# A change to a kernel

A Trainium2 kernel in raw Bass for eight cores. Each change is traced through the code before it is run; then its result is given, and at the end why.

## The inputs

From the reference program:

~~~python
kernel_name = 'mk_hybrid_d1_jaxref_r8_25d5ce'
~~~

The reference program's inputs, by name, type and shape, before any split over the cores:

~~~text
L0_attn_a_x: float32 [2, 1024, 128]
L0_attn_a_w_qkv: float32 [8, 16, 48]
L0_attn_a_w_proj: float32 [8, 16, 16]
L0_attn_a_b_proj: float32 [128]
L0_attn_b_ln1_g: float32 [128]
L0_attn_b_ln1_b: float32 [128]
L0_attn_b_w_qkv: float32 [128, 384]
L0_attn_b_b_qkv: float32 [384]
L0_attn_b_w_out: float32 [128, 128]
L0_attn_b_b_out: float32 [128]
L0_attn_b_ln2_g: float32 [128]
L0_attn_b_ln2_b: float32 [128]
L0_attn_b_w1: float32 [128, 512]
L0_attn_b_b1: float32 [512]
L0_attn_b_w2: float32 [512, 128]
L0_attn_b_b2: float32 [128]
L0_ffn_router_w: float32 [8, 128]
L0_ffn_w1: float32 [8, 512, 128]
L0_ffn_b1: float32 [8, 512]
L0_ffn_w2: float32 [8, 128, 512]
L0_ffn_b2: float32 [8, 128]
~~~

## The kernel

This version passes the check below. Parts that the changes do not touch are left out, as marked.

~~~python
from contextlib import ExitStack
import numpy as np
import concourse.bass as bass
from concourse import mybir
F32 = mybir.dt.float32
F32R = mybir.dt.float32r
BF16 = mybir.dt.bfloat16
ALU = mybir.AluOpType
ACT = mybir.ActivationFunctionType
AX = mybir.AxisListType.X
P = 128
B, N, CORES = 2, 1024, 8
OWN = B * N // CORES
BK = 64
TQ = OWN + BK
NT = N // P
H, D = 16, 8
SCALE = float(D) ** -0.5
EPS = 1e-5
PAIRS, QUADS = H // 2, H // 4
E, FF = 8, 512
FC = FF // P
WINDOWS = OWN // BK
GROUPS, ROWS = 4, 32
ONES_HI, ONES_LO = 3 * D, 3 * D + 1
KT2 = NT // 2
OWN_AT = BK
COLS0 = ((0, OWN_AT, P), (1, OWN_AT + P, P), (2, 0, BK))
COLS1 = ((0, 0, P), (1, P, P))
FIRST = dict(ident=P, wk=P, wq=P, rows1=1, maskg=GROUPS, hmask=2, pad=1)
SECOND = dict(wv=P)
LATER = dict(wpa=P, bpa=P, rw=E, b1e=E * FC, colb=12, maskh=H, hm=2,
             wqkvb=3 * P, bvb=P, bob=P, b2b=P, wob=P, w1b=FF, w2b=FC * P)
# ... lines 34 to 80 stand in the diff
    return sum(x[0] == "max" for x in SLOTTED[:SLOTTED.index(("max", p, c)) + 1])
def offsets(sizes):
    at, found = 0, {}
    for name, n in sizes.items():
# ... lines 85 to 87 left out
def build(nc, dram, out):
    with ExitStack() as ctx:
        def sb(name, shape, dt=F32, stack=ctx):
            return stack.enter_context(nc.sbuf_tensor(name, shape, dt))
        sems = {}
        def S(name):
            if name not in sems:
                sems[name] = ctx.enter_context(nc.semaphore(name))
            return sems[name]
# ... lines 97 to 104 left out
        ident, wk, wq, rows1, maskg, hmask = (c1[k] for k in ("ident", "wk", "wq", "rows1", "maskg", "hmask"))
        wv = c4["wv"]
# ... lines 107 to 114 left out
        X = sb("X", [P, NT, P])
        XN = sb("XN", [P, NT, P])
        HN = sb("HN", [P, 3, P])
        rs = sb("rs", [P, 3, H])
        st = sb("st", [P, NT, 6])
        mv = sb("mv", [P, NT, 2])
        rstd = sb("rstd", [P, NT])
        rstd2 = sb("rstd2", [P, 3])
        mhalf = sb("mhalf", [P, NT])
# ... lines 124 to 127 left out
        warmth = sb("warmth", [P, 512], BF16)
        XT = sb("XT", [P, N])
        WR = [sb(f"WR{j}", [P, 2, FF]) for j in range(2)]
        WH = sb("WH", [P, E, 2, FF], F32R)
# ... lines 132 to 153 stand in the diff
            XH = sb("XH", [P, TQ], F32R, two)
            XL = sb("XL", [P, TQ], F32R, two)
            CB = sb("CB", [P, E, TQ], F32, two)
            L = sb("L", [P, 3, E], F32, two)
            beats = sb("beats", [P, 3, E, E], BF16, two)
            ties = sb("ties", [P, 3, E, E], BF16, two)
            rank = sb("rank", [P, 3, E], F32, two)
            lmax = sb("lmax", [P, 3], F32, two)
            apart = sb("apart", [P, 3], F32, two)
            ratios = sb("ratios", [P, 3], F32, two)
            comb = sb("comb", [P, 3, E], F32, two)
            cres = sb("cres", [P, 3, E], F32, two)
            combT = sb("combT", [E, TQ], F32, two)
            yw = [sb(f"yw{j}", [P, TQ], F32, two) for j in range(2)]
            acc = sb("acc", [P, TQ], F32, two)
            with ExitStack() as hidden:
                G = [sb(f"G{j}", [P, FC, TQ], F32, hidden) for j in range(2)]
                GH = [sb(f"GH{j}", [P, FC, TQ], F32R, hidden) for j in range(2)]
                GL = [sb(f"GL{j}", [P, FC, TQ], F32R, hidden) for j in range(2)]
            QF = sb("QF", [P, OWN], F32, two)
            QM = sb("QM", [P, WINDOWS, H, BK], F32, two)
            KT = sb("KT", [P, TQ], F32, two)
            Vb = sb("Vb", [P, WINDOWS, H, 32], F32, two)
            PB = [sb(f"PB{j}", [P, 4, P], F32, two) for j in range(4)]
            PT = [sb(f"PT{j}", [P, 4, P], F32, two) for j in range(4)]
            mxb = sb("mxb", [P, 4, PAIRS // 2], F32, two)
            OTb = sb("OTb", [P, 2, QUADS, P], F32, two)
# ... lines 181 to 187 stand in the diff
        block = ctx.enter_context(nc.Block())
        LATE_TURNS = 2 * WINDOWS - 2
        WITH_HALO, ALONE = ((0, P), (1, P), (2, BK)), ((0, P), (1, P))
        NORM_TILES = dict(na=tuple((t, P) for t in range(NT)), n0=WITH_HALO, nb=WITH_HALO,
# ... lines 192 to 203 left out
        def norm_apply(ve, tag, x, dst, i, rstd_count):
            t, n = NORM_TILES[tag][i]
            ve.wait_ge(S("norm_rstd"), rstd_count)
            nc.vector.tensor_scalar(dst[0:n, t, :], x[0:n, t, :], mv[0:n, t, 0:1], rstd[0:n, t:t + 1],
                                    ALU.subtract, ALU.mult).then_inc(S(f"{tag}_normed"), 1)
# ... lines 209 to 215 left out
        def copy_sums(act, tag, dst, done):
            for i, (t, n) in enumerate(NORM_TILES[tag]):
                act.wait_ge(S("norm_stats"), norm_at[tag] + i + 1)
                nc.scalar.activation(dst[0:n, t, :], sums(tag)(t, n), ACT.Copy).then_inc(S(done), 1)
        RSTD_AT = dict(na=0, n0=2, nb=3, nb2=5, n1=6)
        def norm_vector(ve, tag, x, dst, ready, copied):
# ... lines 222 to 228 left out
            for i in range(len(tiles)):
                ve.wait_ge(S(copied), i + 1)
                norm_apply(ve, tag, x, dst, i, RSTD_AT[tag] + 1)
        def norm_guard(ve, lo, hi, moments, to, scale, eps):
            ve.wait_ge(S("norm_moments"), moments)
            nc.vector.tensor_scalar(to[:, lo:hi], mv[:, lo:hi, 1], scale, eps, ALU.mult, ALU.add).then_inc(S("norm_guarded"), 1)
# ... lines 235 to 237 left out
        def keep_warm(n, bank=5):
            for _ in range(n):
                nc.tensor.matmul(ps[:, bank, :], warmth[:, 0:P], warmth[:, :], start=True, stop=True)
        def turn(pe, src, cols, bank, normed):
            for i, (t, at, n) in enumerate(cols):
                pe.wait_ge(S(normed), i + 1)
                last = nc.tensor.transpose(ps[:, bank, at:at + n], src[0:n, t, :], ident[0:n, 0:n])
# ... lines 245 to 249 left out
        class Mixture:
# ... lines 251 to 258 left out
            def tensor(self, pe):
                n, e0 = self.n, self.e0
                def up(e):
                    for f in range(FC):
# ... lines 263 to 265 left out
                        for k, (a, x) in enumerate(((WH, XH), (WL, XH), (WH, XL))):
                            if e == 0 and f == 0 and k == 2:
                                pe.wait_ge(self.sem("xl"), 1)
                            ins = nc.tensor.matmul(ps[:, UB[f], 0:n], a[:, e, 0, w], x[:, 0:n],
                                                   start=(k == 0), stop=(k == 2))
                        ins.then_inc(S("up_done"), 1)
                        if (e, f) == COMBINE_AT:
                            pe.wait_ge(self.sem("weights"), 1)
                            for t, at, k in self.cols:
                                last = nc.tensor.transpose(ps[0:E, TB, at:at + k], comb[0:k, t, :], ident[0:k, 0:k])
                            last.then_inc(self.sem("combT_full"), 1)
                def down(e):
# ... lines 278 to 285 left out
                    for half in range(2):
# ... lines 287 to 301 left out
                        for f in chunks:
                            ins = product(f, WH, GL, 2)
                    ins.then_inc(S("down_done"), 1)
                pe.wait_ge(S(self.residual), len(self.cols))
                for t, at, k in self.cols:
                    last = nc.tensor.transpose(ps[:, YB[0], at:at + k], X[0:k, t, :], ident[0:k, 0:k])
                last.then_inc(S("residual_turned"), 1)
                keep_warm(*self.warm)
                for i, (t, at, k) in enumerate(self.cols):
                    pe.wait_ge(S(self.normed), i + 1)
                    for bank in (CBB, TB):
                        last = nc.tensor.transpose(ps[:, bank, at:at + k], XN[0:k, t, :], ident[0:k, 0:k])
# ... lines 314 to 316 left out
                for t, at, k in self.cols:
                    last = nc.tensor.matmul(ps[0:k, CBB, t * E:(t + 1) * E], XT[:, at:at + k], rw, start=True, stop=True)
# ... lines 319 to 333 left out
                for t, at, k in self.cols:
                    nc.tensor.matmul(sums("nb")(t, k), yw[(E - 1) % 2][:, at:at + k], ident, start=False, stop=True,
                                     skip_group_check=True).then_inc(self.sem("y_turned"), 1)
# ... lines 337 to 411 left out
            def route(self, ve, first_half, second_half):
                done = self.sem("route")
                count = [0]
# ... lines 415 to 421 left out
                for t, _, k in self.cols:
                    ins = nc.vector.tensor_copy(L[0:k, t, :], ps[0:k, CBB, t * E:(t + 1) * E])
# ... lines 424 to 457 left out
                both = step(nc.vector.scalar_tensor_tensor(c, r, 0.0, c, ALU.is_equal, ALU.add))
# ... lines 459 to 462 left out
            def sync(self, sp):
# ... lines 464 to 467 left out
                sp.dma_start(CB[:, :, 0:self.n], combs.unsqueeze(0).broadcast_to([P, E, self.n])).then_inc(self.sem("cb_in"), 16)
# ... lines 469 to 482 left out
        def _(sp):
# ... lines 484 to 489 left out
            def weights_in(e):
                if e >= 2:
                    sp.wait_ge(S("w_low"), 4 * (e - 1))
# ... lines 493 to 506 left out
        def _(g):
# ... lines 508 to 513 left out
            def split_weights(first_chunk, last_chunk):
                for chunk in range(first_chunk, last_chunk):
                    e, i = chunk // 4, chunk % 4
                    if i == 0:
                        g.wait_ge(S(f"w_in{e % 2}"), 16 * (e // 2 + 1))
                    c = (slice(None), i // 2, slice(256 * (i % 2), 256 * (i % 2) + 256))
                    wh, wl, raw = WH[:, e][c], WL[:, e][c], WR[e % 2][c]
                    nc.gpsimd.tensor_copy(wh, raw).then_inc(S("w_high"), 1)
# ... lines 522 to 528 stand in the diff
                j, par = p % 2, p % 2
                heads = mp[:, j, :, :].rearrange("p t (g r) -> p t g r", g=GROUPS)[:, :, 2 * j:2 * j + 2, :]
                g.wait_ge(S("max_done"), max_number(p, 4))
                nc.gpsimd.tensor_scalar(ms[:, par, 2, :], hmask, mxh[:, par:par + 1], None, ALU.mult).then_inc(S("max_halo"), 1)
                g.wait_ge(S("max_own"), p + 1)
                g.wait_ge(S("max_halo"), p + 1)
                nc.gpsimd.tensor_copy(heads[:, :, :, ONES_HI], ms[:, par, :, :]).then_inc(S("max_high"), 1)
# ... lines 536 to 559 stand in the diff
            mix0.gpsimd(g)
            norm_power(g, 0, 3, RSTD_AT["nb"] + 1, rstd2)
            norm_power(g, 0, 3, RSTD_AT["nb"] + 2, rstd)
            g.wait_ge(S("later_in"), 16)
# ... lines 564 to 567 left out
            for w, h in ((1, slice(8, H)), (2, slice(0, H)), (3, slice(0, H))):
                nh = h.stop - h.start
                nc.gpsimd.tensor_tensor(QM[:, w, h, :], QF[:, w * BK:(w + 1) * BK].unsqueeze(1).broadcast_to([P, nh, BK]),
                                        maskh[:, h].unsqueeze(2).broadcast_to([P, nh, BK]), ALU.mult).then_inc(S("qm_late"), 1)
            g.wait_ge(S("hbv_set"), 1)
            g.wait_ge(S("vb_scaled"), 2)
            for w0, w1, bias in ((0, 1, hbv), (1, WINDOWS, bvb)):
                v = Vb[:, w0:w1, :, 0:D]
                nc.gpsimd.tensor_tensor(v, v, bias.rearrange("p (h d) -> p h d", h=H).unsqueeze(1)
                                        .broadcast_to([P, w1 - w0, H, D]), ALU.add).then_inc(S("vb_out"), 1)
            g.wait_ge(S("m0_x"), 2)
            g.wait_ge(S("norm_rstd"), RSTD_AT["nb"] + 2)
            for t, n in ALONE:
                nc.gpsimd.tensor_scalar(XN[0:n, t, :], X[0:n, t, :], mv[0:n, t, 0:1], rstd[0:n, t:t + 1],
                                        ALU.subtract, ALU.mult).then_inc(S("nb_normed"), 1)
            g.wait_ge(S("nb_normed"), 2)
            nc.gpsimd.tensor_tensor(XN[:, 0:2, :], XN[:, 0:2, :], bob.unsqueeze(1).broadcast_to([P, 2, P]),
# ... lines 585 to 587 left out
            nc.gpsimd.tensor_tensor(XN[:, 0:2, :], XN[:, 0:2, :], b2b.unsqueeze(1).broadcast_to([P, 2, P]),
                                    ALU.add).then_inc(S("xn_biased"), 1)
            g.wait_ge(S("xn_biased"), 2)
            nc.gpsimd.tensor_tensor(X[:, 0:2, :], X[:, 0:2, :], XN[:, 0:2, :], ALU.add).then_inc(S("x_plus"), 1)
            norm_power(g, 0, 2, RSTD_AT["n1"] + 1, rstd)
            mix1.gpsimd(g)
        @block.scalar
# ... lines 595 to 601 stand in the diff
            nc.scalar.activation(exact[:, :], halves[:, 0:EXACT], ACT.Copy).then_inc(S("exact_out"), 1)
            act.wait_ge(S("na_turned"), 1)
            nc.scalar.activation(XT[:, 0:512], ps[:, 0, :], ACT.Copy).then_inc(S("xt_first"), 1)
# ... lines 605 to 621 stand in the diff
            k_high(0)
# ... lines 623 to 656 stand in the diff
            for t, at, n in COLS0:
                act.wait_ge(S("o_back"), t + 1)
                nc.scalar.activation(XT[:, at:at + n], ps[:, BACK[t], 0:n], ACT.Copy).then_inc(S("o_xt"), 1)
            nc.scalar.activation(warm[:, :], mhalf[:, 0:1], ACT.Gelu)
            copy_sums(act, "n0", X, "x1")
            mix0.scalar(act)
            nc.scalar.activation(warm[:, :], mhalf[:, 0:1], ACT.Exp)
            copy_sums(act, "nb", X, "m0_x")
            act.wait_ge(S("b_turned"), 1)
            nc.scalar.activation(XT[:, 0:TQ], ps[:, TB, 0:TQ], ACT.Identity, bias=colb[:, LN1B:LN1B + 1],
# ... lines 667 to 672 left out
            nc.scalar.activation(KT[:, P:TQ], ps[:, 4, P:TQ], ACT.Identity, bias=colb[:, BKC:BKC + 1]).then_inc(S("bk_out"), 1)
            act.wait_ge(S("b_q"), 2)
            nc.scalar.activation(QF[:, :], ps[:, 5, 0:OWN], ACT.Identity, bias=colb[:, BQ:BQ + 1]).then_inc(S("bq_out"), 1)
            def b_exp(u):
                act.wait_ge(S("b_shifted"), u + 1)
                nc.scalar.activation(PB[u % 4][:, :, :], PB[u % 4][:, :, :], ACT.Exp).then_inc(S("b_exp"), 1)
            def b_pt(u):
# ... lines 680 to 682 left out
                nc.scalar.activation(PT[u % 4][:, :, :], ps[:, 4 + u % 2, :].rearrange("p (a n) -> p a n", a=4),
                                     ACT.Copy).then_inc(S("b_pt"), 1)
            def b_xt(t):
                act.wait_ge(S("ob_back"), t + 1)
                nc.scalar.activation(XT[:, t * P:(t + 1) * P], ps[:, 2 + t, 0:P], ACT.Copy).then_inc(S("ob_xt"), 1)
            def b_out(u):
# ... lines 689 to 691 left out
                nc.scalar.activation(OTb[:, w // 2, 2 * i:2 * i + 2, at:at + BK],
                                     ps[:, 6 + i, 0:2 * BK].rearrange("p (q n) -> p q n", q=2),
                                     ACT.Copy).then_inc(S("ob_out"), 1)
# ... lines 695 to 715 left out
            nc.scalar.activation(XT[:, 0:OWN], ps[:, TB, 0:OWN], ACT.Identity, bias=colb[:, LN2B:LN2B + 1],
                                 scale=colb[:, LN2G:LN2G + 1]).then_inc(S("b2_xt"), 1)
            for f in range(FC):
                act.wait_ge(S("mlp_up"), f + 1)
                nc.scalar.activation(Gb[:, f, :], ps[:, f, 0:OWN], ACT.Gelu, bias=colb[:, B1C + f:B1C + f + 1])\
# ... lines 721 to 723 left out
            for t in range(2):
                act.wait_ge(S("m1_y_turned"), t + 1)
                nc.scalar.activation(X[:, t, :], sums("nb")(t, P), ACT.Copy).then_inc(S("m1_x"), 1)
        @block.vector
# ... lines 728 to 734 stand in the diff
                        ve.wait_ge(S(f"x_in{half}"), 16)
                    norm_moments(ve, "na", of_x, t)
                for t in range(4 * half, 4 * half + 4):
                    norm_aggregate(ve, "na", t)
# ... lines 739 to 745 left out
            nc.vector.tensor_copy(XT[:, 512:1024], ps[:, 1, :]).then_inc(S("xt_second"), 1)
            def k_low(i):
                c = slice(512 * i, 512 * i + 512)
                ve.wait_ge(S("k_high"), i + 1)
                nc.vector.tensor_tensor(KL[:, c], ps[:, KB[i], :], KH[:, c], ALU.subtract).then_inc(S("k_low"), 1)
            k_low(0)
            ve.wait_ge(S("q_high"), 1)
            nc.vector.tensor_tensor(QLO[:, :], ps[:, QB, 0:TQ], QHI[:, :], ALU.subtract).then_inc(S("q_low"), 1)
            k_low(1)
            def head_norm(q, bank):
# ... lines 756 to 760 left out
                for i, (t0, t1, n) in enumerate(((0, 2, P), (2, 3, BK))):
# ... lines 762 to 764 left out
                    nc.vector.tensor_tensor(
                        HN[0:n, t0:t1, 32 * q:32 * q + 32].rearrange("p t (h d) -> p t h d", h=4), o[:, :, :, 0:D],
                        r.unsqueeze(3).broadcast_to([n, t1 - t0, 4, D]), ALU.mult).then_inc(S("o_normed"), 1)
            seen = 0
            for item in SLOTTED:
                banks = MB[slot_of(item)]
                if item[0] == "max":
                    _, p, c = item
                    seen += 1
                    par, scores = p % 2, ps[:, banks[0]:banks[1] + 1, :]
# ... lines 775 to 788 left out
            for t, _, n in COLS0:
                ve.wait_ge(S("o_turned"), QUADS + t)
                nc.vector.reciprocal(rs[0:n, t, 4 * QUADS - 4:4 * QUADS],
                                     ps[0:n, LAST[t], 0:P].rearrange("p (h c) -> p h c", h=4)[:, :, D]).then_inc(S("rs_ready"), 1)
            for t, _, n in COLS0:
                ve.wait_ge(S("rs_ready"), 2 * QUADS - 1 + t)
                nc.vector.tensor_tensor(
                    HN[0:n, t, P - 32:P].rearrange("p (h d) -> p h d", h=4),
                    ps[0:n, LAST[t], 0:P].rearrange("p (h c) -> p h c", h=4)[:, :, 0:D],
                    rs[0:n, t, 4 * QUADS - 4:4 * QUADS].unsqueeze(2).broadcast_to([n, 4, D]), ALU.mult).then_inc(S("o_normed"), 1)
# ... lines 799 to 808 left out
            for t, n in WITH_HALO:
                ve.wait_ge(S("m0_x"), t + 1)
                nc.vector.tensor_scalar(HN[0:n, t, :], X[0:n, t, :], mv[0:n, t, 0:1], rstd2[0:n, t:t + 1],
                                        ALU.subtract, ALU.mult).then_inc(S("nb1_normed"), 1)
            ve.wait_ge(S("b_q"), 1)
            def spread(w, i):
                h = slice(8 * i, 8 * i + 8)
                q = ps[:, 3, w * BK:(w + 1) * BK].unsqueeze(1).broadcast_to([P, 8, BK])
                nc.vector.scalar_tensor_tensor(QM[:, w, h, :], q, colb[:, BQ:BQ + 1], maskh[:, h].unsqueeze(2).broadcast_to([P, 8, BK]),
                                               ALU.add, ALU.mult).then_inc(S("qm_early"), 1)
# ... lines 819 to 833 left out
            def b_norm(t):
# ... lines 835 to 838 left out
                nc.vector.tensor_tensor(HN[:, t, :].rearrange("p (h d) -> p h d", h=H), o[:, :, 0:D],
                                        rs[:, t, :].unsqueeze(2).broadcast_to([P, H, D]), ALU.mult).then_inc(S("ob_normed"), 1)
# ... lines 841 to 848 left out
            for t, u in enumerate(range(LATE_TURNS, 2 * WINDOWS)):
                b_pt(u)
                b_norm(t)
            norm_vector(ve, "nb2", XN, HN, "b_projected", "xb")
            norm_vector(ve, "n1", X, XN, "mlp_down", "x3")
            mix1.vector(ve)
# ... lines 855 to 861 stand in the diff
                nc.tensor.transpose(ps[:, 0, OWN_AT + t * P:OWN_AT + (t + 1) * P], XN[:, t, :], ident)
            pe.wait_ge(S("na_normed"), 4)
            halo_and_rest = ps[:, 0:2, :].rearrange("p b n -> p (b n)")[:, 0:2 * TQ].rearrange("p (a n) -> p a n", a=2)[:, :, 0:BK]
            nc.tensor.transpose(halo_and_rest, XN[:, 2, :], ident)
            nc.tensor.transpose(ps[:, 0, TQ + BK:512], XN[:, 3, :], ident).then_inc(S("na_turned"), 1)
            pe.wait_ge(S("na_normed"), NT)
            for t in range(4, NT):
                last = nc.tensor.transpose(ps[:, 1, (t - 4) * P:(t - 3) * P], XN[:, t, :], ident)
            last.then_inc(S("na_turned"), 1)
            for i in range(2):
                pe.wait_ge(S(("xt_first", "xt_second")[i]), 1)
                nc.tensor.matmul(ps[:, KB[i], :], wk, XT[:, 512 * i:512 * i + 512], start=True, stop=True).then_inc(S("k_full"), 1)
# ... lines 874 to 907 stand in the diff
                at = SLOTTED.index(item)
                if at == 0:
                    pe.wait_ge(S("q_low"), 1)
                if at == 1:
                    pe.wait_ge(S("k_low"), 2)
                if at < 2:
                    return
                before = SLOTTED[at - 2]
                if before[0] == "max":
                    pe.wait_ge(S("max_done"), max_number(*before[1:]))
                else:
                    pe.wait_ge(S("o_normed"), 2 * (before[1] + 1))
            def do_max(p, c):
# ... lines 921 to 929 stand in the diff
                        last = nc.tensor.matmul(ps[:, banks[h], :], QA0[r, q, at:at + P], KS[r, q, 512 * i:512 * i + 512],
                                                start=True, stop=True)
                else:
                    pe.wait_ge(S("halo_spread"), q + 1)
                    both = QHB0[:, q, 2 * j:2 * j + 2, :].rearrange("p h n -> p (h n)")
                    for i in range(2):
                        last = nc.tensor.matmul(ps[:, banks[i], :], both, KS[:, q, 512 * i:512 * i + 512], start=True, stop=True)
                last.then_inc(S("max_full"), 1)
            def do_norm(q):
                bank = MB[slot_of(("norm", q))][0]
                slot_free(("norm", q))
                pe.wait_ge(S("o_out"), q + 1)
                for t, at, n in COLS0:
                    last = nc.tensor.transpose(ps[0:n, bank, t * P:(t + 1) * P], OT[:, q, at:at + n], ident)
# ... lines 944 to 998 stand in the diff
            pe.wait_ge(S("unit_out"), len(UNITS))
            pe.wait_ge(S("o_normed"), 2 * QUADS - 2)
            pe.wait_ge(S("x_biased"), 3)
            for t, n in ALONE:
                put_residual("n0", X, t, n)
            for i, (t, at, n) in enumerate(COLS0):
                pe.wait_ge(S("o_out"), QUADS + i)
                nc.tensor.transpose(ps[0:n, LAST[t], 0:P], OT[:, QUADS - 1, at:at + n], ident).then_inc(S("o_turned"), 1)
            put_residual("n0", X, *WITH_HALO[-1])
            for t, at, n in COLS0:
                pe.wait_ge(S("o_normed"), 2 * QUADS - 1 + t)
                nc.tensor.transpose(ps[:, BACK[t], 0:n], HN[0:n, t, :], ident[0:n, 0:n]).then_inc(S("o_back"), 1)
            keep_warm(1)
            pe.wait_ge(S("later_in"), 16)
            for t, at, n in COLS0:
                pe.wait_ge(S("o_xt"), t + 1)
                nc.tensor.matmul(sums("n0")(t, n), XT[:, at:at + n], wpa, start=False, stop=True, skip_group_check=True)\
# ... lines 1016 to 1020 left out
            turn(pe, HN, COLS0, TB, "nb1_normed").then_inc(S("b_turned"), 1)
            keep_warm(3, 3)
            pe.wait_ge(S("b_xt"), 1)
            nc.tensor.matmul(ps[:, 1, 0:P], wqkvb[:, P:2 * P], XT[:, 0:P], start=True, stop=True).then_inc(S("b_k"), 1)
            nc.tensor.matmul(ps[:, 3, 0:OWN], wqkvb[:, 0:P], XT[:, BK:TQ], start=True, stop=True).then_inc(S("b_q"), 1)
            nc.tensor.matmul(ps[:, 4, P:TQ], wqkvb[:, P:2 * P], XT[:, P:TQ], start=True, stop=True).then_inc(S("b_k"), 1)
            nc.tensor.matmul(ps[:, 5, 0:OWN], wqkvb[:, 0:P], XT[:, BK:TQ], start=True, stop=True).then_inc(S("b_q"), 1)
            def b_all_values():
                for w in range(WINDOWS):
                    last = nc.tensor.matmul(ps[:, 6, w * P:(w + 1) * P], XT[:, w * BK:w * BK + P], wqkvb[:, 2 * P:3 * P],
                                            start=True, stop=True)
                last.then_inc(S("b_v"), 1)
            def b_scores(u):
# ... lines 1034 to 1044 left out
                for a in range(4):
                    h = 2 * (4 * i + a)
                    last = nc.tensor.matmul(ps[:, u % 4, a * P:(a + 1) * P], QM[:, w, h:h + 2, :].rearrange("p j n -> p (j n)"),
                                            KT[:, w * BK:w * BK + P], start=False, stop=(a == 3), skip_group_check=True)
                last.then_inc(S("b_scored"), 1)
            def b_turn(u):
# ... lines 1051 to 1053 left out
                for a in range(4):
                    last = nc.tensor.transpose(ps[:, 4 + u % 2, a * P:(a + 1) * P], PB[u % 4][:, a, :], ident)
                last.then_inc(S("b_pturned"), 1)
            def b_values(u):
# ... lines 1058 to 1066 left out
                for g in range(8):
                    last = nc.tensor.matmul(ps[32 * (g % 4):32 * (g % 4) + 32, 6 + i, (g // 4) * BK:(g // 4 + 1) * BK],
# ... lines 1069 to 1071 left out
            def b_heads(t):
                pe.wait_ge(S("b_shifted"), 5 + t)
                for q in range(QUADS):
                    if q % 2 == 0:
                        pe.wait_ge(S("ob_out"), 4 * t + 3 + q // 2)
                    last = nc.tensor.transpose(ps[:, t, q * P:(q + 1) * P], OTb[:, t, q, :], ident)
# ... lines 1078 to 1115 left out
            for f in range(FC):
                pe.wait_ge(S("mlp_gelu"), f + 1)
                for t in range(2):
                    ins = nc.tensor.matmul(sums("n1")(t, P), Gb[:, f, t * P:(t + 1) * P], w2b[:, f, :],
# ... lines 1120 to 1124 left out
def kernel(**inputs):
# ... lines 1126 to 1139 left out
    selkh, selkl, selqh, selql = (np.zeros((P, P), f32) for _ in range(4))
    for r in range(P):
        at = ROWS * (r % ROWS // D) + r % D
        selkh[r, at] = selkh[r, at + D] = selkl[r, at + 2 * D] = 1
        selqh[r, at] = selqh[r, at + 2 * D] = selql[r, at + D] = 1
    rows1 = np.zeros((P, 1), f32)
    rows1[ONES_HI::ROWS] = rows1[ONES_LO::ROWS] = 1
    maskg = np.repeat(np.eye(GROUPS, dtype=f32), ROWS, axis=0)
# ... lines 1148 to 1170 left out
    shared = {
        "first": pack(FIRST, dict(ident=np.eye(P, dtype=f32), wk=wqkv[:, P:2 * P], wq=wqkv[:, 0:P], rows1=rows1,
                                  maskg=maskg, hmask=hmask, pad=np.zeros((P, 1), f32)), f32),
# ... lines 1174 to 1184 left out
    for c in range(CORES):
        row, start = c // (CORES // B), OWN * (c % (CORES // B))
        order = np.roll(np.arange(N), BK - start)
        order = np.concatenate([order[BK:TQ], order[0:BK], order[TQ:]])
# ... lines 1189 to 1201 left out
~~~

## The check

Each version is built for the chip and then run in the instruction-level simulator with its race detector on. The run must end, and the outputs must be finite and agree with the reference within bounds. A version can fail by a data race, a semaphore race, a deadlock, NaN or inf, wrong values, a read of memory that it has not written, or a refusal by the build. The simulator fills memory that was never written with NaN and refuses most reads of bytes that still belong to an earlier tile. The race detector takes semaphore waits and drains, with what follows from them, as order. Queue order serves between TensorE's matmuls and transposes, except in the row-tile case below; on another engine it does not order a compute instruction's write after an earlier compute instruction's read, whatever the distance. It also counts as data races, when nothing orders them, two engines on one PSUM bank and 32-partition quadrant, reads included; two matmuls from different row tiles of one tiling mode into one bank and quadrant; and two Pool instructions in which different Q7 cores both read or both write the same 16 partitions, the cores being counted from each operand's start partition. A wait on an engine's compute instruction covers its earlier compute instructions. Most reads of SBUF or PSUM bytes last written under another tensor's name are refused, padding included.

## Change 1, to the kernel above

~~~diff
--- before.py
+++ after.py
@@ -34,47 +34,57 @@
 HALVES = dict(selkh=P, selkl=P, selqh=P, selql=P, identb=P, twoh=BK, causal=P, tri=E * E)
 EXACT = 5 * P + BK
 LN1G, LN1B, LN2G, LN2B, BQ, BKC, B1C = 0, 1, 2, 3, 4, 5, 6
-STACKS = [("k", 0, 0), ("q", 0), ("k", 0, 1), ("k", 1, 1), ("k", 1, 0), ("k", 2, 0), ("q", 1), ("q", 2),
-          ("k", 2, 1), ("k", 3, 1), ("k", 3, 0), ("q", 3), ("v", 0), ("v", 1)]
-STACK_BANKS = 4
-STACKED_BY = (3, 7, 9, 12)
-def units_of(q):
-    even, odd = 2 * q, 2 * q + 1
-    seq = [("own", even, g, a) for a in range(KT2) for g in (0, 1)]
-    seq += [("turn", odd), ("own", odd, 2, 0), ("own", odd, 3, 0)]
-    seq += [("halo", q, a) for a in range(KT2)]
-    seq += [("own", odd, 2, 1), ("own", odd, 3, 1), ("own", odd, 2, 2)]
-    if q < QUADS - 1:
-        seq += [("turn", odd + 1)]
-    return seq + [("own", odd, 3, 2), ("own", odd, 2, 3), ("own", odd, 3, 3)]
-UNITS = [("turn", 0)] + [u for q in range(QUADS) for u in units_of(q)]
+STACKS = [("k", 0, 0), ("k", 1, 0), ("q", 0), ("q", 1), ("k", 0, 1), ("k", 1, 1), ("k", 2, 0), ("k", 3, 0),
+          ("k", 2, 1), ("k", 3, 1), ("q", 2), ("q", 3), ("v", 0), ("v", 1)]
+STACK_BANK = (0, 2, 1, 3, 0, 1, 2, 3, 0, 1, 2, 3, 0, 1)
+COPIED = [("k", 0, 0), ("q", 0), ("k", 1, 0), ("k", 0, 1), ("q", 1), ("k", 1, 1)] + STACKS[6:]
+def copied(*stack):
+    return COPIED.index(stack) + 1
+def copied_quad(q):
+    return max(copied("k", q, 0), copied("k", q, 1), copied("q", q))
+def bank_before(s):
+    at = max((r for r in range(s) if STACK_BANK[r] == STACK_BANK[s]), default=None)
+    return 0 if at is None else copied(*STACKS[at])
+MAX = ("max",)
+AHEAD = [("stacks", 0, 4), MAX, MAX, ("stacks", 4, 6), MAX, ("stacks", 6, 8), MAX, ("stacks", 8, 10), MAX,
+         ("stacks", 10, 12), MAX, ("values", 0), MAX, ("values", 1), ("turn", 0)]
+def quad_order(q):
+    e, o, last = 2 * q, 2 * q + 1, q == QUADS - 1
+    more = [] if last else [MAX]
+    back = [("pv", q - 1, k) for k in range(4, NT)] if q else []
+    order = back[0:2] + [("own", e, 0)] + more + [("own", e, 1)] + more + back[2:4] + [("own", e, 2)] + more
+    if q:
+        order += [("turn", o), ("out", q - 1)]
+    order += [("own", e, 3)] + more
+    if not q:
+        order += [("turn", o)]
+    order += more + [("own", o, 0)] + more + [("own", o, 1)] + more + [("halo", q, 0), ("halo", q, 1)]
+    if q:
+        order += [("norm", q - 1)]
+    order += [("pv", q, 0), ("pv", q, 1), ("own", o, 2)] + 2 * more
+    if not last:
+        order += [("turn", e + 2)]
+    order += [("pv", q, 2), ("pv", q, 3), ("own", o, 3)] + more + [("halo", q, 2), ("halo", q, 3)] + more
+    return order
+def numbered(order):
+    count = 0
+    for item in order:
+        if item == MAX:
+            item = ("max", count // 5, count % 5)
+            count += 1
+        yield item
+MAIN = list(numbered(AHEAD + [x for q in range(QUADS) for x in quad_order(q)]))
+UNITS = []
+for item in MAIN:
+    if item[0] == "own":
+        UNITS += [item + (0,), item + (1,)]
+    elif item[0] in ("turn", "halo"):
+        UNITS.append(item)
 RING = 3
+WARM_UNTIL = 7
+SLOTTED = [x for x in MAIN if x[0] in ("max", "norm")]
 def unit_at(*unit):
     return UNITS.index(unit)
-PV_AFTER = [(("halo", 0, 3), 0), (("own", 1, 2, 1), 1), (("own", 1, 3, 2), 2), (("own", 1, 2, 3), 3),
-            (("own", 2, 1, 0), 4), (("own", 2, 0, 1), 5), (("own", 2, 1, 1), 6), (("own", 2, 0, 2), 7)]
-VALUES_AFTER, NORM_AFTER = ("own", 0, 0, 3), ("own", 1, 3, 0)
-MAX_AHEAD = 7
-def in_quad(unit, q):
-    return (unit[0], unit[1] + (q if unit[0] == "halo" else 2 * q)) + unit[2:]
-def extras(unit):
-    todo = []
-    done = UNITS.index(unit)
-    for i in range(MAX_AHEAD, 5 * PAIRS):
-        n = i - MAX_AHEAD
-        if 2 * n + n // 5 == done:
-            todo.append(("max", i // 5, i % 5))
-    for q in range(QUADS):
-        todo += [("pv", q, k) for at, k in PV_AFTER if in_quad(at, q) == unit]
-        if q and unit == in_quad(VALUES_AFTER, q):
-            todo.append(("values", q - 1))
-        if q and unit == in_quad(NORM_AFTER, q):
-            todo.append(("norm", q - 1))
-    return todo
-AHEAD = [("stack", 0), ("stack", 2), ("max", 0, 0), ("max", 0, 1), ("stack", 4), ("max", 0, 2), ("max", 0, 3), ("stack", 6),
-         ("max", 0, 4), ("stack", 8), ("max", 1, 0), ("stack", 10), ("values", 0), ("max", 1, 1), ("values", 1)]
-MAIN = AHEAD + [x for u in UNITS for x in extras(u)]
-SLOTTED = [x for x in MAIN if x[0] in ("max", "norm")]
 def slot_of(item):
     return SLOTTED.index(item) % 2
 def max_number(p, c):
@@ -132,22 +142,22 @@
         WL = sb("WL", [P, E, 2, FF], F32R)
         with ExitStack() as one:
             exact = sb("exact", [P, EXACT], F32R, one)
+            KH = sb("KH", [P, N], F32R, one)
+            KL = sb("KL", [P, N], F32R, one)
+            QHI = sb("QHI", [P, TQ], F32R, one)
+            QLO = sb("QLO", [P, TQ], F32R, one)
             KS = sb("KS", [P, QUADS, N], F32R, one)
             QA0 = sb("QA0", [P, QUADS, TQ], F32R, one)
-            QM1 = sb("QM1", [P, GROUPS, TQ], F32R, one)
+            QA1 = sb("QA1", [P, TQ], F32R, one)
             QHB0 = sb("QHB0", [P, QUADS, GROUPS, BK], F32R, one)
+            QHB1 = sb("QHB1", [P, 2, GROUPS, BK], F32R, one)
             Vs = sb("Vs", [P, NT, H, 32], F32, one)
             OT = sb("OT", [P, QUADS, TQ], F32, one)
+            EX = sb("EX", [P, KT2, GROUPS, 2, TQ], F32, one)
             mxa = sb("mxa", [P, 2, 2, 2, 2], F32, one)
             mxh = sb("mxh", [P, 2], F32, one)
             ms = sb("ms", [P, 2, 3, 2], F32, one)
             mp = sb("mp", [P, 2, 3, P], F32R, one)
-            with ExitStack() as early:
-                KH = sb("KH", [P, N], F32R, early)
-                KL = sb("KL", [P, N], F32R, early)
-                QHI = sb("QHI", [P, TQ], F32R, early)
-                QLO = sb("QLO", [P, TQ], F32R, early)
-            EX = sb("EX", [P, KT2, GROUPS, 2, TQ], F32, one)
         selkh, selkl, selqh, selql, identr = (exact[:, P * i:P * i + P] for i in range(5))
         twohr = exact[:, 5 * P:EXACT]
         with ExitStack() as two:
@@ -181,7 +191,7 @@
             Gb = sb("Gb", [P, FC, OWN], F32, two)
         ps = ctx.enter_context(nc.psum_tensor("ps", [P, 8, 512], F32))
         OB, MB = 3, ((4, 5), (6, 7))
-        KB, QB = (4, 6), 5
+        KB, QB, WARM = (4, 6), 5, 7
         LAST = (6, 5, 7)
         BACK = (0, 6, 3)
         UB, YB, CBB, TB = (0, 1, 2, 3), (4, 5, 6, 7), 6, 7
@@ -522,7 +532,7 @@
                     g.wait_ge(S("w_high"), chunk + 1)
                     nc.gpsimd.tensor_tensor(wl, raw, wh, ALU.subtract).then_inc(S("w_low"), 1)
             def halo_queries(q):
-                g.wait_ge(S("stack_out"), STACKS.index(("q", q)) + 1)
+                g.wait_ge(S("stack_out"), copied("q", q))
                 nc.gpsimd.tensor_tensor(QHB0[:, q, :, :], QA0[:, q, 0:BK].bitcast(F32).unsqueeze(1).broadcast_to([P, GROUPS, BK]),
                                         maskg.unsqueeze(2).broadcast_to([P, GROUPS, BK]), ALU.mult).then_inc(S("halo_spread"), 1)
             def max_parts(p):
@@ -536,24 +546,39 @@
                 g.wait_ge(S("max_high"), p + 1)
                 nc.gpsimd.tensor_tensor(heads[:, :, :, ONES_LO], ms[:, par, :, :], heads[:, :, :, ONES_HI], ALU.subtract)\
                   .then_inc(S("max_low"), 1)
-            split_weights(0, 2)
+            def halo_shifted(p, before, count):
+                j = p % 2
+                r = slice(2 * ROWS * j, 2 * ROWS * (j + 1))
+                g.wait_ge(S(before), count)
+                g.wait_ge(S("unit_out"), unit_at("turn", p) + 1)
+                nc.gpsimd.tensor_tensor(QHB1[r, p // 2 % 2, 2 * j:2 * j + 2, :],
+                                        QA1[r, 0:BK].bitcast(F32).unsqueeze(1).broadcast_to([2 * ROWS, 2, BK]),
+                                        maskg[r, 2 * j:2 * j + 2].unsqueeze(2).broadcast_to([2 * ROWS, 2, BK]),
+                                        ALU.mult).then_inc(S("halo_set"), 1)
+                g.wait_ge(S("halo_set"), p + 1)
+            split_weights(0, 1)
             halo_queries(0)
-            split_weights(2, 4)
+            split_weights(1, 3)
             g.wait_ge(S("parts_clear"), 2)
             max_parts(0)
             halo_queries(1)
+            halo_shifted(0, "halo_spread", 2)
             g.wait_ge(S("later_in"), 16)
             nc.gpsimd.tensor_tensor(hbk[:, :], colb[:, BKC:BKC + 1], hm[:, 0:1], ALU.mult).then_inc(S("hbk_set"), 1)
             nc.gpsimd.tensor_scalar(hbv[:, :], bvb, hm[:, 1:2], None, ALU.mult).then_inc(S("hbv_set"), 1)
             for t, n in ((0, P), (1, P), (2, BK)):
                 nc.gpsimd.tensor_tensor(X[0:n, t, :], X[0:n, t, :], bpa[0:n, :], ALU.add).then_inc(S("x_biased"), 1)
             max_parts(1)
+            split_weights(3, 4)
+            halo_shifted(1, "w_low", 4)
             split_weights(4, 6)
             for p in range(2, PAIRS):
                 if p % 2 == 0 and p + 2 < PAIRS:
                     halo_queries(p // 2 + 1)
                 max_parts(p)
-                split_weights(3 * p, 3 * p + 3)
+                split_weights(3 * p, 3 * p + 2)
+                halo_shifted(p, "w_low", 3 * p + 2)
+                split_weights(3 * p + 2, 3 * p + 3)
             split_weights(3 * PAIRS, 4 * E)
             norm_power(g, 0, 3, RSTD_AT["n0"] + 1, rstd)
             nc.gpsimd.memset(L[:, :, :], 0.0).then_inc(S("l_clear"), 1)
@@ -595,7 +620,6 @@
         def _(act):
             act.wait_ge(S("consts_set"), 1)
             nc.scalar.activation(warm[:, :], mhalf[:, 0:1], ACT.Exp)
-            act.wait_ge(S("parts_clear"), 2)
             act.wait_ge(S("first_in"), 16)
             nc.scalar.activation(wq, wq, ACT.Copy, scale=SCALE).then_inc(S("wq_scaled"), 1)
             act.wait_ge(S("halves_in"), 16)
@@ -605,17 +629,18 @@
             def k_high(i):
                 act.wait_ge(S("k_full"), i + 1)
                 nc.scalar.activation(KH[:, 512 * i:512 * i + 512], ps[:, KB[i], :], ACT.Copy).then_inc(S("k_high"), 1)
-            def stack_out(s):
-                kind, bank = STACKS[s][0], s % STACK_BANKS
+            def stack_out(stack):
+                s = STACKS.index(stack)
+                kind, bank = stack[0], STACK_BANK[s]
                 act.wait_ge(S("stacked"), s + 1)
                 if kind == "k":
-                    _, q, i = STACKS[s]
+                    _, q, i = stack
                     nc.scalar.activation(KS[:, q, 512 * i:512 * i + 512], ps[:, bank, :], ACT.Identity, bias=rows1)\
                       .then_inc(S("stack_out"), 1)
                 elif kind == "q":
-                    nc.scalar.activation(QA0[:, STACKS[s][1], :], ps[:, bank, 0:TQ], ACT.Copy).then_inc(S("stack_out"), 1)
+                    nc.scalar.activation(QA0[:, stack[1], :], ps[:, bank, 0:TQ], ACT.Copy).then_inc(S("stack_out"), 1)
                 else:
-                    i = STACKS[s][1]
+                    i = stack[1]
                     act.wait_ge(S("vs_set"), 1)
                     nc.scalar.activation(Vs[:, 4 * i:4 * i + 4, :, 0:D].rearrange("p m h d -> p (m h) d"),
                                          ps[:, bank, :].rearrange("p (m d) -> p m d", d=D), ACT.Copy).then_inc(S("stack_out"), 1)
@@ -623,34 +648,39 @@
             act.wait_ge(S("q_full"), 1)
             nc.scalar.activation(QHI[:, :], ps[:, QB, 0:TQ], ACT.Copy).then_inc(S("q_high"), 1)
             k_high(1)
-            for s in range(len(STACKS)):
-                stack_out(s)
+            for stack in COPIED:
+                stack_out(stack)
             def values_out(q):
                 act.wait_ge(S("pv_done"), NT * (q + 1))
                 nc.scalar.activation(OT[:, q, :], ps[:, OB, 0:TQ], ACT.Copy).then_inc(S("o_out"), 1)
-            for k, unit in enumerate(UNITS):
+            def turn_out(p):
+                k, r = unit_at("turn", p), slice(2 * ROWS * (p % 2), 2 * ROWS * (p % 2 + 1))
                 act.wait_ge(S("unit_full"), k + 1)
-                scores = ps[:, k % RING, :]
-                if unit[0] == "turn":
-                    for g in (2 * (unit[1] % 2), 2 * (unit[1] % 2) + 1):
-                        r = slice(ROWS * g, ROWS * g + ROWS)
-                        last = nc.scalar.activation(QM1[r, g, :], scores[r, 0:TQ], ACT.Copy)
-                    last.then_inc(S("unit_out"), 1)
-                elif unit[0] == "own":
-                    _, p, g, a = unit
+                nc.scalar.activation(QA1[r, :], ps[r, k % RING, 0:TQ], ACT.Copy).then_inc(S("unit_out"), 1)
+            def own_exp(p, a):
+                for h in range(2):
+                    k, g = unit_at("own", p, a, h), 2 * (p % 2) + h
                     if p >= 2:
                         act.wait_ge(S("pv_done"), NT * (p // 2 - 1) + 2 * a + 2)
-                    nc.scalar.activation(EX[:, a, g, :, OWN_AT:TQ], scores.rearrange("p (b n) -> p b n", b=2), ACT.Exp)\
+                    act.wait_ge(S("unit_full"), k + 1)
+                    nc.scalar.activation(EX[:, a, g, :, OWN_AT:TQ], ps[:, k % RING, :].rearrange("p (b n) -> p b n", b=2), ACT.Exp)\
                       .then_inc(S("unit_out"), 1)
-                else:
-                    _, q, a = unit
-                    if q:
-                        act.wait_ge(S("pv_done"), NT * (q - 1) + 2 * a + 2)
-                    nc.scalar.activation(EX[:, a, :, :, 0:BK], scores.rearrange("p (b g n) -> p g b n", b=2, g=GROUPS), ACT.Exp)\
-                      .then_inc(S("unit_out"), 1)
-                for item in extras(unit):
-                    if item[0] == "values":
-                        values_out(item[1])
+            def halo_exp(q, a):
+                k = unit_at("halo", q, a)
+                if q:
+                    act.wait_ge(S("pv_done"), NT * (q - 1) + 2 * a + 2)
+                act.wait_ge(S("unit_full"), k + 1)
+                nc.scalar.activation(EX[:, a, :, :, 0:BK], ps[:, k % RING, :].rearrange("p (b g n) -> p g b n", b=2, g=GROUPS), ACT.Exp)\
+                  .then_inc(S("unit_out"), 1)
+            for item in MAIN:
+                if item[0] == "turn":
+                    turn_out(item[1])
+                if item[0] == "own":
+                    own_exp(*item[1:])
+                if item[0] == "halo":
+                    halo_exp(*item[1:])
+                if item[0] == "out":
+                    values_out(item[1])
             for t, at, n in COLS0:
                 act.wait_ge(S("pv_done"), NT * QUADS)
                 nc.scalar.activation(OT[:, QUADS - 1, at:at + n], ps[:, OB, at:at + n], ACT.Copy).then_inc(S("o_out"), 1)
@@ -728,7 +758,7 @@
         def _(ve):
             nc.vector.memset(warmth[:, :], 0.0).then_inc(S("warmth_set"), 1)
             nc.vector.memset(mp[:, :, :, :].rearrange("p j t c -> p (j t c)").bitcast(F32), 0.0).then_inc(S("parts_clear"), 1)
-            nc.vector.memset(QM1[:, :, :].rearrange("p g n -> p (g n)").bitcast(F32), 0.0).then_inc(S("parts_clear"), 1)
+            nc.vector.memset(QHB1[:, :, :, :].rearrange("p s g n -> p (s g n)").bitcast(F32), 0.0).then_inc(S("parts_clear"), 1)
             for half in range(2):
                 for t in range(4 * half, 4 * half + 4):
                     if t % 4 == 0:
@@ -855,7 +885,7 @@
         @block.tensor
         def _(pe):
             pe.wait_ge(S("warmth_set"), 1)
-            keep_warm(18)
+            keep_warm(20, WARM)
             pe.wait_ge(S("first_in"), 16)
             for t in range(2):
                 pe.wait_ge(S("na_normed"), t + 1)
@@ -874,34 +904,35 @@
                 if i == 0:
                     pe.wait_ge(S("wq_scaled"), 1)
                     nc.tensor.matmul(ps[:, QB, 0:TQ], wq, XT[:, 0:TQ], start=True, stop=True).then_inc(S("q_full"), 1)
-            def do_stack(first_of_two):
-                two = (first_of_two, first_of_two + 1)
-                for part in range(2):
-                    for s in two:
-                        bank, q = s % STACK_BANKS, STACKS[s][1]
-                        r = slice(ROWS * q, ROWS * q + ROWS)
-                        if part == 0 and s >= STACK_BANKS:
-                            pe.wait_ge(S("stack_out"), s - STACK_BANKS + 1)
-                        if STACKS[s][0] == "k":
-                            i = STACKS[s][2]
-                            c = slice(512 * i, 512 * i + 512)
-                            pe.wait_ge(S("exact_out"), 1)
-                            pe.wait_ge(S("k_low" if part else "k_high"), i + 1)
-                            ins = nc.tensor.matmul(ps[:, bank, :], (selkh, selkl)[part][r, :], (KH, KL)[part][r, c],
-                                                   start=(part == 0), stop=(part == 1))
-                        else:
-                            pe.wait_ge(S("q_low" if part else "q_high"), 1)
-                            ins = nc.tensor.matmul(ps[:, bank, 0:TQ], (selqh, selql)[part][r, :], (QHI, QLO)[part][r, :],
-                                                   start=(part == 0), stop=(part == 1))
-                        if part:
-                            ins.then_inc(S("stacked"), 1)
+            def do_stacks(first_one, last_one):
+                groups = [range(s, s + 2) for s in range(first_one, last_one, 2)]
+                for two in groups:
+                    for part in range(2):
+                        for s in two:
+                            bank, q = STACK_BANK[s], STACKS[s][1]
+                            r = slice(ROWS * q, ROWS * q + ROWS)
+                            if part == 0 and bank_before(s):
+                                pe.wait_ge(S("stack_out"), bank_before(s))
+                            if STACKS[s][0] == "k":
+                                i = STACKS[s][2]
+                                c = slice(512 * i, 512 * i + 512)
+                                pe.wait_ge(S("exact_out"), 1)
+                                pe.wait_ge(S("k_low" if part else "k_high"), i + 1)
+                                ins = nc.tensor.matmul(ps[:, bank, :], (selkh, selkl)[part][r, :], (KH, KL)[part][r, c],
+                                                       start=(part == 0), stop=(part == 1))
+                            else:
+                                pe.wait_ge(S("q_low" if part else "q_high"), 1)
+                                ins = nc.tensor.matmul(ps[:, bank, 0:TQ], (selqh, selql)[part][r, :], (QHI, QLO)[part][r, :],
+                                                       start=(part == 0), stop=(part == 1))
+                            if part:
+                                ins.then_inc(S("stacked"), 1)
             def do_values(i):
                 s = STACKS.index(("v", i))
-                pe.wait_ge(S("stack_out"), s - STACK_BANKS + 1)
+                pe.wait_ge(S("stack_out"), bank_before(s))
                 pe.wait_ge(S("second_in"), 16)
                 for t in range(4):
                     m = 4 * i + t
-                    last = nc.tensor.matmul(ps[:, s % STACK_BANKS, t * P:(t + 1) * P], XT[:, m * P:(m + 1) * P], wv,
+                    last = nc.tensor.matmul(ps[:, STACK_BANK[s], t * P:(t + 1) * P], XT[:, m * P:(m + 1) * P], wv,
                                             start=True, stop=True)
                 last.then_inc(S("stacked"), 1)
             def slot_free(item):
@@ -921,9 +952,11 @@
                 q, j = p // 2, p % 2
                 banks = MB[slot_of(("max", p, c))]
                 slot_free(("max", p, c))
+                if 2 <= 5 * p + c < WARM_UNTIL:
+                    keep_warm(2, banks[0])
                 if c < 4:
                     t, i = c % 2, c // 2
-                    pe.wait_ge(S("stack_out"), 2 if p == 0 and i == 0 else STACKED_BY[q])
+                    pe.wait_ge(S("stack_out"), copied("q", 0) if p == 0 and i == 0 else copied_quad(q))
                     for h in range(2):
                         r = slice(ROWS * (2 * j + h), ROWS * (2 * j + h + 1))
                         at = OWN_AT + P * t
@@ -944,55 +977,68 @@
                 last.then_inc(S("o_turned"), 1)
             def do_pv(q, k):
                 a, b = k // 2, k % 2
-                pe.wait_ge(S("unit_out"), 1 + max(unit_at("own", 2 * q + 1, 3, a), unit_at("halo", q, a)))
+                pe.wait_ge(S("unit_out"), 1 + max(unit_at("own", 2 * q + 1, a, 1), unit_at("halo", q, a)))
                 if k == 0 and q:
                     pe.wait_ge(S("o_out"), q)
                 for h in range(4):
                     last = nc.tensor.matmul(ps[32 * h:32 * h + 32, OB, 0:TQ], Vs[:, k, 4 * q + h, :], EX[:, a, h, b, :],
                                             start=(k == 0), stop=(k == NT - 1))
                 last.then_inc(S("pv_done"), 1)
-            def do_turn(bank, p):
-                q, j = p // 2, p % 2
+            def ring_free(k):
+                if k >= RING:
+                    pe.wait_ge(S("unit_out"), k - RING + 1)
+            def do_turn(p):
+                q, j, k = p // 2, p % 2, unit_at("turn", p)
+                bank = k % RING
+                if p == 0:
+                    pe.wait_ge(S("stack_out"), len(STACKS))
+                ring_free(k)
                 nc.tensor.matmul(ps[:, bank, 0:TQ], identr, QA0[:, q, :], start=True, stop=False, skip_group_check=True)
                 pe.wait_ge(S("max_low"), p + 1)
                 for t, at, n in COLS0:
                     last = nc.tensor.matmul(ps[:, bank, at:at + n], mp[:, j, t, :], identr if t < 2 else twohr,
                                             start=False, stop=(t == 2), skip_group_check=True)
-                return last
-            def do_own(bank, p, g, a):
+                last.then_inc(S("unit_full"), 1)
+            def do_own(p, a):
+                k = unit_at("own", p, a, 0)
                 pe.wait_ge(S("unit_out"), unit_at("turn", p) + 1)
                 for b in range(2):
                     at = P * (2 * a + b)
-                    last = nc.tensor.matmul(ps[:, bank, OWN * b:OWN * (b + 1)], KS[:, p // 2, at:at + P], QM1[:, g, OWN_AT:TQ],
-                                            start=True, stop=True, skip_group_check=True)
-                return last
-            def do_halo(bank, q, a):
-                pe.wait_ge(S("unit_out"), unit_at("turn", 2 * q + 1) + 1)
+                    for h in range(2):
+                        g = 2 * (p % 2) + h
+                        r = slice(ROWS * g, ROWS * g + ROWS)
+                        if b == 0:
+                            ring_free(k + h)
+                        ins = nc.tensor.matmul(ps[:, (k + h) % RING, OWN * b:OWN * (b + 1)], KS[r, p // 2, at:at + P], QA1[r, OWN_AT:TQ],
+                                               start=True, stop=True, skip_group_check=True)
+                        if b:
+                            ins.then_inc(S("unit_full"), 1)
+            def do_halo(q, a):
+                k = unit_at("halo", q, a)
+                ring_free(k)
+                pe.wait_ge(S("halo_set"), 2 * q + 2)
                 for b in range(2):
                     at = P * (2 * a + b)
-                    last = nc.tensor.matmul(ps[:, bank, OWN * b:OWN * (b + 1)], KS[:, q, at:at + P],
-                                            QM1[:, :, 0:BK], start=True, stop=True, skip_group_check=True)
-                return last
-            for item in AHEAD:
-                if item[0] == "stack":
-                    do_stack(item[1])
-                elif item[0] == "values":
+                    last = nc.tensor.matmul(ps[:, k % RING, OWN * b:OWN * (b + 1)], KS[:, q, at:at + P],
+                                            QHB1[:, q % 2, :, :].rearrange("p g n -> p (g n)"), start=True, stop=True, skip_group_check=True)
+                last.then_inc(S("unit_full"), 1)
+            for item in MAIN:
+                if item[0] == "stacks":
+                    do_stacks(*item[1:])
+                if item[0] == "values":
                     do_values(item[1])
-                else:
+                if item[0] == "max":
                     do_max(*item[1:])
-            pe.wait_ge(S("stack_out"), len(STACKS))
-            for k, unit in enumerate(UNITS):
-                if k >= RING:
-                    pe.wait_ge(S("unit_out"), k - RING + 1)
-                fill = dict(turn=do_turn, own=do_own, halo=do_halo)[unit[0]]
-                fill(k % RING, *unit[1:]).then_inc(S("unit_full"), 1)
-                for item in extras(unit):
-                    if item[0] == "max":
-                        do_max(*item[1:])
-                    if item[0] == "pv":
-                        do_pv(*item[1:])
-                    if item[0] == "norm":
-                        do_norm(item[1])
+                if item[0] == "turn":
+                    do_turn(item[1])
+                if item[0] == "own":
+                    do_own(*item[1:])
+                if item[0] == "halo":
+                    do_halo(*item[1:])
+                if item[0] == "pv":
+                    do_pv(*item[1:])
+                if item[0] == "norm":
+                    do_norm(item[1])
             for k in range(4, NT):
                 do_pv(QUADS - 1, k)
             pe.wait_ge(S("max_done"), 5 * PAIRS)
~~~

### Trace

1. Hunks in order.
 - Tables: `STACKS`, `STACK_BANK`, `COPIED`, `MAIN`, `UNITS` are rebuilt; `extras` is gone; `WARM_UNTIL` is new.
 - SBUF: `QM1` goes; `QA1` and `QHB1` come in; `KH`, `KL`, `QHI`, `QLO` no longer lie under `EX`.
 - `WARM` is bank 7.
 - Pool: `halo_queries` uses `copied`; new `halo_shifted` (`halo_set`); weight splits are re-spaced.
 - Scalar: the `parts_clear` wait goes; copies follow `COPIED`; units follow `MAIN`.
 - Vector: the memset moves to `QHB1`.
 - Tensor: `keep_warm(20, WARM)`, paired stacks, warming inside `do_max`, and `do_own` on 32 rows in two banks.

2. Stack banks. `copied` gives k00=1, q0=2, k10=3, k01=4, q1=5, k11=6, then 7 to 14. `bank_before(4)` (bank 0) is 1; (5), bank 1 after q0, is 2; (6), bank 2, is 3; (7), bank 3, is 5; (8) is 4; (9) is 6; (12) is 9; (13) is 10. Each names the true earlier reader. Scalar waits `stacked` s+1, and TensorE increments in s order. Both parts of one stack use the same row group and bank, and the pair uses distinct banks, so no two row tiles meet. Bank 1's first stack: its earlier reader is the Vector copy, and TensorE has already waited `xt_second`. This closes.

3. Could the reordered copies stall the first maxima? Max (0,0) and (0,1) need `stack_out` 2, copied from stacks 0 and 2, both issued. Max (0,2) needs `copied_quad(0)`=4; k01 is stack 4, issued by `("stacks", 4, 6)` just before. Quad 1 needs 6, quad 2 needs 11, quad 3 needs 12, all inside the 14 that turn 0 waits for. No stall.

4. Count of maxima: 7 in `AHEAD`, 11 in each of quads 0, 1 and 2: 7+33=40=5*PAIRS. Turn p needs `max_low` p+1, hence maximum number 5p+4. Issued before turn 1: 11 (needs 10); turn 2: 16 (needs 15); turn 3: 21 (needs 20); turn 4: 27 (needs 25); turn 6: 38 (needs 35); turn 7: 40. All are ahead.

5. Does Pool now close a cycle, since `halo_shifted(p)` waits for turn p before `max_parts(p+1)`? Turn 1 needs `max_parts(1)`, which follows `halo_shifted(0)`, which waits for turn 0, earlier on TensorE. Before turn 6, maxima reach p=7; should the maxima's parity buffers need `max_parts(5)`, that needs turn 4, earlier. `halo_queries(2)` sits behind turn 1, and its user, maximum 24, comes in quad 1; `halo_queries(3)` sits behind turn 3, and its user, maximum 34, comes in quad 2. No cycle is visible.

6. Weight loading: `sp.wait_ge(S("w_low"), 4 * (e - 1))`. Chunk 3 now lies behind the wait for `later_in` and turn 0. If sync issued `later_in` or `second_in` after weights for e=2, that would stall. Lines 484 to 506, which decide, are left out; nothing printed shows such an order.

7. Q7 cores. `halo_shifted(1)` starts at partition 64, so its cores differ from a 0-based instruction on the same partitions. Its wait counts: p=0 `halo_spread` 2, just issued by `halo_queries(1)`; p=1 `w_low` 4 after chunks 0..3; p=2 `w_low` 8 after chunks to 7; p=7 `w_low` 23. Each names the preceding Pool instruction, and `halo_set` p+1 is awaited afterwards. The Trainium skill's GPSIMD page asks for such a semaphore wait where a Pool instruction reads partitions that a different core wrote in the preceding Pool instruction; here the waits serve the check's rule on different Q7 cores and the same 16 partitions.

8. `QHB1`: the zeros come from Vector, and Pool waits `parts_clear` 2 before its first write. Odd p writes rows 64..127 of groups 2 and 3, even p rows 0..63 of groups 0 and 1; the rest stays zero. `do_halo` waits `halo_set` 2q+2. Slot reuse: quad q+2 writes after turn 2q+4, issued in quad q+1, behind `halo(q,3)` on TensorE. Ordered.

9. `QA1` reuse: `turn_out(p+2)` overwrites rows read by `own(p,*)` and by Pool. TensorE's turn 2 follows `own(0,3)`, and turn 3 follows `own(1,3)`. Turn p+2 also waits `max_low` p+3, which Pool issues after waiting `halo_set` p+1. Scalar waits that turn's `unit_full`, so both readers are covered. First reads wait `unit_out` for the turn. The slice `ps[r, k % RING, 0:TQ]` with r 64..127 is a legal Scalar read.

10. `do_own(0,0)`: units 1 and 2, banks 1 and 2, row groups 0 and 1. Do row tiles share a bank? h=0 stays in bank k and h=1 in k+1; both halves b of one bank use the same row group. Reuse waits `ring_free`: unit 3 waits `unit_out` 1, unit 4 waits 2. Increments follow unit order, and the skill's TensorE page says MATMULs finish in program order.

11. Warming: `keep_warm(2, banks[0])` uses 128 rows and is followed at once by 32-row maxima in the same bank. Is that a row-tile conflict? The PSUM rule names different row tiles of one tiling mode; 128 against 32 rows are two modes, and queue order serves. It comes after `slot_free`, so Vector has left the bank. The opening use of bank 7 precedes any reader.

12. `EX` reuse in quad 1: `own(2,0)` waits `pv_done` 2, `own(2,1)` 4, `own(2,2)` 6, `own(2,3)` 8. TensorE issues pv 0..3 in quad 0, 4 and 5 before `own(2,0)`, 6 and 7 before `own(2,2)`. `pv(0,4)` needs `own(1,2)` and `halo(0,2)`, already filled. `("out", 0)` follows all eight, and `pv(1,0)` waits `o_out` 1. Last quad: the final pv are issued after the loop, before Scalar's closing copies. No cycle.

13. Removed wait: Scalar's `parts_clear` guarded writes to `QM1`, which no longer exists; `QHB1` is guarded on Pool.

14. Space. Phase one: exact 2816, KH+KL 8192, QHI+QLO 2560, KS 16384, QA0 5120, QA1 1280, QHB0 4096, QHB1 2048, Vs 16384, OT 5120, EX 40960, mp 3072, small 120: 108152. Common printed tensors: 89100. Packed constants: about 12856 if the halves are bf16. Sum about 210108, against about 208 KiB. Lines 97 to 127 hide a few tensors (`hbv` is 512 bytes, `warm` and `hbk` small). It seems to fit, with under 3 KiB spare; the total cannot be formed exactly.

15. Forecast: a pass. The riskiest new access is Pool's `QHB1` write starting at partition 64, closed by `g.wait_ge(S(before), count)` and the `halo_set` wait. The residual doubts are the tight SBUF total and the unseen sync order of step 6.

Verdict before the run: it passes the check (chance of passing: 77 in 100).

### Result

The version passed the check. It also gave the right result on a Trainium2 chip.

## Why change 1 passed

A near version failed with a data race:

~~~text
RaceCondition: Single-core race (core 0)
WRITE(QHB1) without proper synchronization with prior op READ(QHB1) which is PE instruction #173, but this WRITE is only synchronized with PE instructions through #157.
Prior Instruction I-1884 :  PE Matmult out=[dt.float32@ps_set+256:[[4096, 128], [1, 256]]] in=[dt.float32r@QHB1_set:[[256, 128], [1, 256]], dt.float32r@KS_set+640:[[4096, 128], [1, 128]]] start_tensor_calc=True stop_tensor_calc=True tile_size=(128, 128) tile_position=(0, 0)  update:S[unit_full]++1
[cut]
~~~

From that version to this one:

~~~diff
--- before.py
+++ after.py
@@ -151,5 +151,5 @@
             QA1 = sb("QA1", [P, TQ], F32R, one)
             QHB0 = sb("QHB0", [P, QUADS, GROUPS, BK], F32R, one)
-            QHB1 = sb("QHB1", [P, GROUPS, BK], F32R, one)
+            QHB1 = sb("QHB1", [P, 2, GROUPS, BK], F32R, one)
             Vs = sb("Vs", [P, NT, H, 32], F32, one)
             OT = sb("OT", [P, QUADS, TQ], F32, one)
@@ -552,5 +552,5 @@
                 g.wait_ge(S(before), count)
                 g.wait_ge(S("unit_out"), unit_at("turn", p) + 1)
-                nc.gpsimd.tensor_tensor(QHB1[r, 2 * j:2 * j + 2, :],
+                nc.gpsimd.tensor_tensor(QHB1[r, p // 2 % 2, 2 * j:2 * j + 2, :],
                                         QA1[r, 0:BK].bitcast(F32).unsqueeze(1).broadcast_to([2 * ROWS, 2, BK]),
                                         maskg[r, 2 * j:2 * j + 2].unsqueeze(2).broadcast_to([2 * ROWS, 2, BK]),
@@ -759,5 +759,5 @@
             nc.vector.memset(warmth[:, :], 0.0).then_inc(S("warmth_set"), 1)
             nc.vector.memset(mp[:, :, :, :].rearrange("p j t c -> p (j t c)").bitcast(F32), 0.0).then_inc(S("parts_clear"), 1)
-            nc.vector.memset(QHB1[:, :, :].rearrange("p g n -> p (g n)").bitcast(F32), 0.0).then_inc(S("parts_clear"), 1)
+            nc.vector.memset(QHB1[:, :, :, :].rearrange("p s g n -> p (s g n)").bitcast(F32), 0.0).then_inc(S("parts_clear"), 1)
             for half in range(2):
                 for t in range(4 * half, 4 * half + 4):
@@ -1021,5 +1021,5 @@
                     at = P * (2 * a + b)
                     last = nc.tensor.matmul(ps[:, k % RING, OWN * b:OWN * (b + 1)], KS[:, q, at:at + P],
-                                            QHB1[:, :, :].rearrange("p g n -> p (g n)"), start=True, stop=True, skip_group_check=True)
+                                            QHB1[:, q % 2, :, :].rearrange("p g n -> p (g n)"), start=True, stop=True, skip_group_check=True)
                 last.then_inc(S("unit_full"), 1)
             for item in MAIN:
~~~

For even `p` from 2 on, the new `halo_shifted` can run a quad ahead of the halo matmuls it feeds, so it could most easily have broken by overwriting `QHB1` while `do_halo` still read it. Turn 2 is issued in quad 0 before `("halo", 0, 2)` and `("halo", 0, 3)`. Pool's wait `unit_at("turn", p) + 1` for p=2 therefore covers only TensorE work up to that turn.

In the near version `QHB1` had a single set, and p=2 wrote the rows and groups that those two later halos of quad 0 still read. The message shows this shape: a WRITE of `QHB1` against a READ by PE instruction #173, ordered only through #157. The message's `KS_set+640` is column 640, tile 5 of quad 0, and only `do_halo` reads `QHB1`, so `halo(0, 2)` with b=1 is the read.

`QHB1[r, p // 2 % 2, 2 * j:2 * j + 2, :]` with `QHB1[:, q % 2, :, :]` gives quad 1 the other set. Set 0 is next written at p=4. Turn 4 is issued in quad 1 after both late halos, so its `unit_out` wait covers their reads. The rule is in the check: a write after a read on another engine needs a semaphore wait that covers the read.

The trace in hindsight. The forecast was right. Step 8 decided it: it takes `QHB1` reuse at quad q+2 and finds turn 2q+4 behind `halo(q,3)`; recounted for q=0 and q=1, that holds. It did not spell out that one set would have failed. Step 15 named the write starting at partition 64 as the riskiest; the near version's race was the write at p=2, which starts at partition 0, against TensorE's reads.

Step 11's "queue order serves" rests on the check's words about one tiling mode; the run reported no race there. Its "followed at once by 32-row maxima" is untrue of maximum 4, whose c is 4: that one takes all 128 rows of `QHB0` and `KS`, which leaves the conclusion unchanged.

Recounted and correct: the `bank_before` values, 40 maxima, `w_low` 23 for p=7, and the listed phase-one tensors, 108152 bytes.

Step 6 rested on left-out sync lines and step 14 on left-out allocations, with the halves' type guessed; the pass settles both doubts. Step 5's parity-buffer clause was conditional, and the run ended without deadlock.

To carry over. When a producer on another engine is moved ahead of a buffer's last readers, find which reader its wait really covers in issue order, and check that a second buffer set carries the rest.
